# A change to a kernel

A Trainium2 kernel in raw Bass. Each change is traced through the code before it is run; then its result is given, and at the end why.

## The inputs

The reference program's inputs, by name, type and shape:

~~~text
x: float32 [12500, 48]
src: int32 [200000]
dst: int32 [200000]
edge_attr_32: float32 [200000, 32]
edge_attr_48: float32 [200000, 48]
L0_gnn_W1: float32 [128, 128]
L0_gnn_b1: float32 [128]
L0_gnn_W2: float32 [128, 48]
L0_gnn_b2: float32 [48]
L1_gnn_eps: float32 [1]
~~~

## The kernel

This version passes the check below. Parts that the changes do not touch are left out, as marked.

~~~python
from contextlib import ExitStack
import concourse.bass as bass
from concourse import mybir
F32 = mybir.dt.float32
BF16 = mybir.dt.bfloat16
I32 = mybir.dt.int32
U32 = mybir.dt.uint32
ALU = mybir.AluOpType
ACT = mybir.ActivationFunctionType
AX = mybir.AxisListType
N = 12500
D = 48
DE = 32
H = 128
E = 200000
P = 128
TILES = 4
GE = P * TILES
UNROLL = 4
WIN = 48
GROUPS = -(-E // GE)
ITERS = -(-GROUPS // UNROLL)
LAST = GROUPS - 1 - (ITERS - 1) * UNROLL
SLOTS = ITERS * UNROLL
EPAD = SLOTS * GE
HALVES = SLOTS // 2
CHUNKS = 10
CN = N // CHUNKS
CB = 10
NP = CN // CB
PAIRS = SLOTS // 2
PARTS = 3
HB = CB // 2
PIECES = 2 * CHUNKS
EARLY = CHUNKS - 1
NORM_ITER = ITERS - 1 - 2 * EARLY
ACCW = P * ITERS
XROWS = N + 1
TROWS = -(-(XROWS + P) // P) * P
NORM_EPS = 1e-5
SHARES = (range(0, CHUNKS // 2), range(CHUNKS // 2, CHUNKS))
ROUND = 1.5 * 2 ** 23
assert CHUNKS * NP * CB == N and NP <= P and ACCW >= N and ITERS <= P and CB * D <= GE and WIN + D + DE == P
assert UNROLL * GE + SLOTS * TILES + TROWS // P * D <= ACCW
def build(nc, x, xT, src_tiles, dst_tiles, dst_groups, e32, e48, w1, w2, b1, b2, eps, ident, iota, center, normed,
          src_rows, src_columns, places, earlier, spare, out):
    ctx = ExitStack()
    with ctx:
        def sb(name, shape, dt=F32):
            return ctx.enter_context(nc.sbuf_tensor(name, shape, dt))
        def pb(name, shape, dt=F32):
            return ctx.enter_context(nc.psum_tensor(name, shape, dt))
        def sem(name):
            return ctx.enter_context(nc.semaphore(name))
        def sems(name, n):
            return [sem(f"{name}{k}") for k in range(n)]
        x1_dram = nc.dram_tensor("x1_dram", (N, D), F32, kind="Internal").ap()
        table = [nc.dram_tensor(f"table{n}_dram", (TROWS, D), F32, kind="Internal").ap() for n in range(2)]
        ident_sb = sb("ident_sb", [P, P])
        iota_sb = sb("iota_sb", [P, WIN])
# ... lines 61 to 81 left out
        idx = sb("idx", [P, UNROLL, TILES], U32)
        edge = sb("edge", [P, UNROLL, TILES, P])
        e48_sb = sb("e48_sb", [P, UNROLL, TILES, D])
        x_win = sb("x_win", [D, UNROLL, WIN])
        w_edge = sb("w_edge", [P, UNROLL, H])
        edgeT = sb("edgeT", [P, 2, GE])
        hT = sb("hT", [H, 2, GE])
        pre1 = sb("pre1", [P, 2, TILES, D])
        msg = sb("msg", [P, 2, TILES, D])
        first_rows = sb("first_rows", [NP, 3, P], I32)
        src_row = sb("src_row", [NP, 2, P], I32)
        row_place = sb("row_place", [NP, P])
        places_sb = sb("places_sb", [NP, CHUNKS])
        at_place = sb("at_place", [NP, 2, CHUNKS, P], BF16)
        src_col = sb("src_col", [P, PAIRS], I32)
        col_place = sb("col_place", [P, PAIRS])
        col_rest = sb("col_rest", [P, PAIRS])
        picked = sb("picked", [P, CB, D])
        split_rest = sb("split_rest", [NP, 1, HB * D])
        acc = [sb("acc0", [P, ACCW]), sb("acc1", [P, ACCW])]
        x1_parts = (acc[0][0:NP, 0:N].rearrange("p (c n) -> p c n", c=CHUNKS)[:, :, 0:PARTS * CB * D // 2].bitcast(BF16)
                    .rearrange("p c (a n) -> p c a n", a=PARTS))
        dst_g = acc[1][0:ITERS, 0:UNROLL * GE].bitcast(I32)
        dst_t = acc[1][:, UNROLL * GE:UNROLL * GE + SLOTS * TILES].bitcast(I32)
        zero_table = acc[1][:, UNROLL * GE + SLOTS * TILES:UNROLL * GE + SLOTS * TILES + TROWS // P * D]
        staged = sb("staged", [D, CN])
        feats = sb("feats", [NP, PIECES, HB * D])
# ... lines 109 to 123 left out
        target = sb("target", [P, 1], U32)
        addend = sb("addend", [P, D])
        ps_t = [pb(f"ps_t{k}", [P, GE]) for k in range(2)]
        ps_h = [pb(f"ps_h{k}", [H, GE]) for k in range(2)]
        ps_a = pb("ps_a", [WIN, H])
        ps_m = pb("ps_m", [P, TILES, D])
        ps_s = pb("ps_s", [D, WIN])
        ps_nodes = pb("ps_nodes", [P, GE])
        ps_picked = [ps[:, 0:CB * D] for ps in ps_h]
        ps_row, ps_merged = ps_t[1][:, 0:P], ps_h[1][:, 0:D]
        s_dst_g = sem("s_dst_g")
        s_dst_t = sem("s_dst_t")
        s_ident = sem("s_ident")
        s_normed = sem("s_normed")
        s_const = sem("s_const")
        s_set = sem("s_set")
        s_table = sem("s_table")
        s_spread = sem("s_spread")
        s_wide = sem("s_wide")
        s_windows = sem("s_windows")
        s_n_wide = sem("s_n_wide")
        s_known = sem("s_known")
        s_prologue = sem("s_prologue")
        s_general = sem("s_general")
        s_passed = sem("s_passed")
        s_xT = sem("s_xT")
        s_x = sem("s_x")
        s_x1 = sem("s_x1")
        s_out = sem("s_out")
        N_CONST = 19
        def layer_sems(n):
            per_slot = {"idx": 2, "edges": 2, "window": UNROLL, "rows": UNROLL, "src_row": 2}
            counts = ("onehot", "awin", "stat", "trans", "edgeT", "pre", "h", "msgp", "sum", "msg", "seg", "acc",
                      "parts", "place", "places", "rest", "ten", "picked", "staged", "nodes",
                      "resid", "square", "var", "std", "rstd", "norm")
            return {**{w: sems(f"s{n}_{w}", k) for w, k in per_slot.items()}, **{w: sem(f"s{n}_{w}") for w in counts}}
        def general_sems(n):
            counts = ("zeroed", "table", "idx", "edges", "dst", "rows", "trans", "edgeT", "pre", "h", "msgp", "sum",
                      "msg", "row", "same", "merged", "addend", "added", "step")
            return {w: sem(f"g{n}_{w}") for w in counts}
        S0, S1 = layer_sems(0), layer_sems(1)
        G0, G1 = general_sems(0), general_sems(1)
        block = ctx.enter_context(nc.Block())
        def wait_group(eng, s, i, u, back=0):
            if isinstance(i, int) and UNROLL * i + u - back < 0:
                return
            eng.wait_ge(s, i * UNROLL + (u - back + 1))
        def wait_count(eng, s, h, per, n):
            if isinstance(h, int) and per * h + n <= 0:
                return
            eng.wait_ge(s, h * per + n)
        def peeled(eng, body, count):
            body(0)
            with eng.Fori(1, count) as i:
                body(i)
        def layer(eng, body):
            body(0, None)
            with eng.Fori(1, NORM_ITER) as i:
                body(i, None)
            with eng.Fori(0, EARLY) as c:
                for h in range(2):
                    body(c * 2 + (NORM_ITER + h), (c, h))
            body(ITERS - 1, None)
        def number(piece, after=0):
            return piece[0] * 2 + (piece[1] + after)
        def gathered(S, u):
            return TILES - 1 if S is S1 and u % 2 else TILES
        def groups_of(i):
            return range(LAST + 1 if last_iteration(i) else UNROLL)
        def first_iteration(i):
            return isinstance(i, int) and i == 0
        def last_iteration(i):
            return isinstance(i, int) and i == ITERS - 1
        def first_group(i, u):
            return first_iteration(i) and u == 0
        def last_group(i, u):
            return last_iteration(i) and u == LAST
        def by_width(eng, general, windowed):
            eng.wait_ge(s_known, 2)
            wide_groups = eng.value_load(n_wide_i[0:1, 0:1], min_val=0, max_val=SLOTS)
            with eng.If(wide_groups > 0):
                general()
            with eng.Else():
                windowed()
        def one(t, piece):
            return t[:, bass.ds(number(piece), 1)]
        def nodes_in_psum(piece):
            bank = ps_t[0] if isinstance(piece[0], int) and piece[1] else ps_nodes
            return bank[0:NP, 0:HB * D].unsqueeze(1)
        def chunks_of(nodes):
            return nodes.rearrange("p (c h) n -> p c (h n)", h=2)
        def by_chunk(sums):
            return sums[0:D, 0:N].rearrange("d (c n) -> d c n", c=CHUNKS)
        def by_node(dram):
            return dram.rearrange("(c p k) f -> p c (k f)", c=CHUNKS, p=NP)
        def store_chunk(sp, n, c):
            S, dram, nodes, done = ((S0, x1_dram, feats, s_x1), (S1, out, resid, s_out))[n]
            sp.wait_ge(S["norm"], number((c, 1), 1))
            sp.dma_start(by_node(dram)[:, bass.ds(c, 1)], chunks_of(nodes)[:, bass.ds(c, 1)]).then_inc(done, 16)
        @block.sync
        def _(sp):
            def load_idx(done, i, h, slot):
                sp.dma_start(idx[:, slot:slot + 2, :].rearrange("p g t -> p (g t)"),
                             src_tiles[:, bass.ds(i * (UNROLL * TILES) + h * 2 * TILES, 2 * TILES)]).then_inc(done, 16)
            def next_idx(S, gathered_in, i, h):
                for u in (2 * h, 2 * h + 1):
                    sp.wait_ge(S["rows"][u], gathered_in * (16 * gathered(S, u)) + 16 * gathered(S, u))
                load_idx(S["idx"][h], i, h, 2 * h)
            def load_e32(done, half, slot):
                sp.dma_start(edge[:, slot:slot + 2, :, 2 * D:P].rearrange("p g t f -> p (g t) f"),
                             e32[bass.ds(half, 1), :, :].rearrange("a p (t f) -> (a p) t f", f=DE)).then_inc(done, 16)
            def load_e48(done, half, slot):
                sp.dma_start(e48_sb[:, slot:slot + 2, :, :].rearrange("p g t f -> p (g t f)"),
                             e48[bass.ds(half, 1), :, :].rearrange("a p n -> (a p) n")).then_inc(done, 16)
            load_idx(S0["idx"][0], 0, 0, 0)
            sp.dma_start(dst_g, dst_groups).then_inc(s_dst_g, 16)
            load_idx(S0["idx"][1], 0, 1, 2)
            sp.dma_start(dst_t, dst_tiles).then_inc(s_dst_t, 16)
            def loads0(i, c):
                for u in groups_of(i):
# ... lines 244 to 249 left out
                    first = sp.value_load(base_row[0:1, bass.ds(i * UNROLL + u, 1)], min_val=0, max_val=N - WIN)
                    sp.dma_start(x_win[:, u, :], xT[:, bass.ds(first, WIN)]).then_inc(S0["window"][u], 16)
                if not last_iteration(i):
                    next_idx(S0, i, i + 1, 0)
                if c is not None:
                    store_chunk(sp, 0, c)
            def loads1(i, c):
                for h in range(2):
                    wait_group(sp, S1["sum"], i, 2 * h + 1, back=UNROLL)
                    load_e48(S1["edges"][h], i * 2 + h, 2 * h)
                    if not last_iteration(i):
                        sp.dma_start(src_row[:, h, :], src_rows[bass.ds(i * 2 + (h + 3), 1), :].to_broadcast([NP, P])).then_inc(S1["src_row"][h], 16)
                    if h == 0 and not first_iteration(i):
                        next_idx(S1, i - 1, i, 1)
                if first_iteration(i):
                    store_chunk(sp, 0, EARLY)
                if not last_iteration(i):
                    next_idx(S1, i, i + 1, 0)
                if c is not None:
                    store_chunk(sp, 1, c)
            def loads_and_stores(loads):
                with sp.Fori(1, NORM_ITER + 2) as i:
                    loads(i, None)
                with sp.Fori(0, EARLY - 1) as c:
                    loads(c * 2 + (NORM_ITER + 2), c)
                    loads(c * 2 + (NORM_ITER + 3), None)
                loads(ITERS - 1, EARLY - 1)
            def windowed():
                loads0(0, None)
                loads_and_stores(loads0)
                sp.wait_ge(S0["trans"], GROUPS)
                load_idx(S1["idx"][0], 0, 0, 0)
                load_idx(S1["idx"][1], 0, 1, 2)
                loads1(0, None)
                loads_and_stores(loads1)
                store_chunk(sp, 1, EARLY)
                sp.wait_ge(s_x1, 16 * CHUNKS)
                sp.wait_ge(s_out, 16 * CHUNKS)
            def general_layer(G, n):
                def loads(h):
                    wait_count(sp, G["added"], h, 32 * TILES, 0)
                    sp.dma_start(idx[:, 0:2, :].rearrange("p g t -> p (g t)"),
                                 src_tiles[:, bass.ds(h * 2 * TILES, 2 * TILES)]).then_inc(G["idx"], 16)
                    (load_e48 if n else load_e32)(G["edges"], h, 0)
                sp.wait_ge(G["zeroed"], 1)
                sp.dma_start(table[n].rearrange("(p r) f -> p (r f)", p=P), zero_table).then_inc(G["table"], 16)
                peeled(sp, loads, HALVES)
                sp.wait_ge(G["added"], 16 * TILES * SLOTS)
                sp.wait_ge(G["table"], 16)
                sp.dma_start(chunks_of(resid), by_node(table[n][0:N, :])).then_inc(G["table"], 16)
            def general():
                for u in range(UNROLL):
                    sp.wait_ge(S0["rows"][u], 16 * TILES)
                sp.dma_start(chunks_of(feats), by_node(x[0:N, :])).then_inc(s_x, 16)
                general_layer(G0, 0)
                for c in range(CHUNKS):
                    store_chunk(sp, 0, c)
                sp.wait_ge(s_x1, 16 * CHUNKS)
                general_layer(G1, 1)
                for c in range(CHUNKS):
                    store_chunk(sp, 1, c)
                sp.wait_ge(s_out, 16 * CHUNKS)
            by_width(sp, general, windowed)
        @block.gpsimd
        def _(pool):
            def gather(cols, rows_of, index, done):
                pool.indirect_dma_start(out=cols, out_offset=None, in_=rows_of,
                                        in_offset=bass.IndirectOffsetOnAxis(ap=index, axis=0)).then_inc(done, 16)
            def gathers(S, rows_of, read, i):
                for u in groups_of(i):
                    pool.wait_ge(S["idx"][u // 2], i * 16 + 16)
                    wait_group(pool, S[read], i, u, back=UNROLL)
                    pool.sem_inc(s_passed, 1)
                    for t in range(gathered(S, u)):
                        gather(edge[:, u, t, D:2 * D], rows_of, idx[:, u, t:t + 1], S["rows"][u])
            gathers(S0, x, "trans", 0)
            def windowed():
                def others(S, rows_of, read):
                    with pool.Fori(1, ITERS - 1) as i:
                        gathers(S, rows_of, read, i)
                    gathers(S, rows_of, read, ITERS - 1)
                others(S0, x, "trans")
                pool.wait_ge(s_x1, 16 * CHUNKS)
                gathers(S1, x1_dram, "sum", 0)
                others(S1, x1_dram, "sum")
            def general_layer(G, n):
                def steps(h):
                    for u in range(2):
                        pool.wait_ge(G["idx"], h * 16 + 16)
                        wait_count(pool, G["dst"], h, 2, u + 1)
                        pool.sem_inc(s_passed, 1)
# ... lines 341 to 352 left out
            def general():
                for u in range(UNROLL):
                    pool.wait_ge(S0["rows"][u], 16 * TILES)
                general_layer(G0, 0)
                pool.wait_ge(s_x1, 16 * CHUNKS)
                general_layer(G1, 1)
            by_width(pool, general, windowed)
        @block.scalar
        def _(act):
            act.dma_start(ident_sb[:, :], ident).then_inc(s_ident, 16)
            act.dma_start(normed_sb[:, :], normed).then_inc(s_normed, 16)
            for dst, src in ((iota_sb[:, :], iota), (w1_dst[:, :], w1[0:D, :]), (w2_sb[:, :], w2), (b1_sb[:, :], b1),
                             (places_sb[:, :], places), (src_col[:, :], src_columns),
                             (first_rows[:, 0, :], src_rows[0:1, :].to_broadcast([NP, P])),
                             (first_rows[:, 1, :], src_rows[1:2, :].to_broadcast([NP, P])),
                             (first_rows[:, 2, :], src_rows[2:3, :].to_broadcast([NP, P])),
                             (b2_sb[:, :], b2.to_broadcast([P, D])), (res_scale[:, :], eps.to_broadcast([P, 1])),
                             (center_sb[:, :], center), (w_full[:, :], w1), (earlier_sb[:, :], earlier),
                             (spare_sb[:, :], spare)):
                act.dma_start(dst, src).then_inc(s_const, 16)
            for u in range(UNROLL):
                act.dma_start(w_edge[D:P, u, :], w1[D:P, :]).then_inc(s_const, 16)
            act.dma_start(acc[0][0:D, 0:N], xT).then_inc(s_xT, 16)
            act.wait_ge(s_const, 16 * N_CONST)
            def squares(S, slot, centred):
                nc.scalar.activation(square[:, slot:slot + 1, :], centred, ACT.Square).then_inc(S["square"], 1)
            def deviations(S, c):
                act.wait_ge(S["var"], number(c, 1))
                nc.scalar.activation(one(std, c), one(var, c), ACT.Sqrt, bias=norm_eps[0:NP, :], scale=1.0 / D).then_inc(S["std"], 1)
            def squares_of_sums(n, S, c):
                act.wait_ge(S["resid" if n else "nodes"], number(c, 1))
                squares(S, c[1], one(resid, c) if n else nodes_in_psum(c))
            def norm_steps_after(n, S, i, c, u):
                if c is not None and c[1] == 0 and u == 0:
                    act.wait_ge(S["acc"], i * UNROLL)
                    nc.scalar.activation(staged[:, :].unsqueeze(1), by_chunk(acc[n])[:, bass.ds(c[0], 1), :],
                                         ACT.Copy).then_inc(S["staged"], 1)
            def steps0(i, c):
                for u in groups_of(i):
                    wait_group(act, S0["pre"], i, u, back=2)
                    wait_group(act, S0["trans"], i, u)
                    nc.scalar.activation(edgeT[:, u % 2, :], ps_t[u % 2][:, :], ACT.Copy).then_inc(S0["edgeT"], 1)
                    if c is not None and u == 2:
                        squares_of_sums(0, S0, c)
                    if c is not None and u == 3:
                        deviations(S0, c)
                    wait_group(act, S0["pre"], i, u, back=UNROLL)
                    wait_group(act, S0["awin"], i, u)
                    nc.scalar.activation(w_edge[0:WIN, u, :], ps_a[:, :], ACT.Copy).then_inc(S0["stat"], 1)
                    wait_group(act, S0["msgp"], i, u, back=2)
                    wait_group(act, S0["pre"], i, u)
                    nc.scalar.activation(hT[:, u % 2, :], ps_h[u % 2][:, :], ACT.Relu, bias=b1_sb[:, :]).then_inc(S0["h"], 1)
                    norm_steps_after(0, S0, i, c, u)
            def steps1(i, c):
                for u in groups_of(i):
                    if c is not None and u == 3:
                        squares_of_sums(1, S1, c)
                    wait_group(act, S1["seg"], i, u, back=2)
                    wait_group(act, S1["sum"], i, u)
                    nc.scalar.activation(msg[:, u % 2, :, :], pre1[:, u % 2, :, :], ACT.Relu).then_inc(S1["msg"], 1)
                    norm_steps_after(1, S1, i, c, u)
                    if c is not None and u == 3:
                        deviations(S1, c)
            def windowed():
                for n, S, steps in ((0, S0, steps0), (1, S1, steps1)):
                    layer(act, steps)
                    for h in range(2):
                        squares_of_sums(n, S, (EARLY, h))
                    for h in range(2):
                        deviations(S, (EARLY, h))
            def norm(S):
                for m in range(PIECES + 1):
                    if m < PIECES:
                        if m >= 2:
                            act.wait_ge(S["var"], m - 1)
                        act.wait_ge(S["resid"], m + 1)
                        squares(S, m % 2, one(resid, divmod(m, 2)))
                    if m >= 1:
                        deviations(S, divmod(m - 1, 2))
            def general_steps0(h):
                for u in range(2):
                    wait_count(act, G0["trans"], h, 2, u + 1)
                    nc.scalar.activation(edgeT[:, 0, :], ps_t[0][:, :], ACT.Copy).then_inc(G0["edgeT"], 1)
                    wait_count(act, G0["pre"], h, 2, u + 1)
                    nc.scalar.activation(hT[:, 0, :], ps_h[0][:, :], ACT.Relu, bias=b1_sb[:, :]).then_inc(G0["h"], 1)
            def general_steps1(h):
                for u in range(2):
                    wait_count(act, G1["sum"], h, 2, u + 1)
                    nc.scalar.activation(msg[:, 0, :, :], pre1[:, 0, :, :], ACT.Relu).then_inc(G1["msg"], 1)
            def general():
                peeled(act, general_steps0, HALVES)
                norm(S0)
                peeled(act, general_steps1, HALVES)
                norm(S1)
            act.wait_ge(s_set, 1)
            nc.scalar.activation(root_eps[:, :], norm_eps[:, :], ACT.Sqrt).then_inc(s_table, 1)
            act.wait_ge(s_table, 1)
            by_width(act, general, windowed)
        @block.tensor
        def _(pe):
# ... lines 453 to 460 left out
            def sum_messages(S, i, u, back):
                wait_group(pe, S["acc"], i, u, back=back + 1)
                wait_group(pe, S["msg"], i, u, back=back)
                v = (u - back) % UNROLL
                for t in range(TILES):
                    last = nc.tensor.matmul(ps_s[:, :], lhsT=msg[:, v % 2, t, :], rhs=edge[:, v, t, 0:WIN],
                                            start=(t == 0), stop=(t == TILES - 1))
                last.then_inc(S["seg"], 1)
            def output_layer(i, u, back):
                v = (u - back) % UNROLL
                wait_group(pe, S0["msg"], i, u, back=back + 1)
                wait_group(pe, S0["h"], i, u, back=back)
                for t in range(TILES):
                    last = nc.tensor.matmul(ps_m[:, t, :], lhsT=hT[:, v % 2, t * P:(t + 1) * P], rhs=w2_sb[:, :],
                                            start=True, stop=True)
                last.then_inc(S0["msgp"], 1)
            def steps0(i, c):
                for u in groups_of(i):
                    pe.wait_ge(S0["window"][u], i * 16 + 16)
                    wait_group(pe, S0["stat"], i, u, back=1)
                    pe.wait_ge(S0["edges"][u // 2], i * 16 + 16)
                    wait_group(pe, S0["onehot"], i, u)
                    wait_group(pe, S0["edgeT"], i, u, back=2)
                    pe.wait_ge(S0["rows"][u], i * (16 * TILES) + 16 * TILES)
                    for t in range(TILES):
                        last = nc.tensor.transpose(ps_t[u % 2][:, t * P:(t + 1) * P], edge[:, u, t, :], ident_sb[:, :])
                    last.then_inc(S0["trans"], 1)
                    nc.tensor.matmul(ps_a[:, :], lhsT=x_win[:, u, :], rhs=w1_dst[:, :], start=True, stop=True).then_inc(S0["awin"], 1)
                    if not first_group(i, u):
                        output_layer(i, u, 1)
                    wait_group(pe, S0["stat"], i, u)
                    wait_group(pe, S0["h"], i, u, back=2)
                    wait_group(pe, S0["edgeT"], i, u)
                    nc.tensor.matmul(ps_h[u % 2][:, :], lhsT=w_edge[:, u, :], rhs=edgeT[:, u % 2, :], start=True, stop=True).then_inc(S0["pre"], 1)
                    if not first_group(i, u):
                        sum_messages(S0, i, u, 1)
                    if c is not None and u == 1:
                        pe.wait_ge(S0["staged"], c[0] + 1)
                        to_nodes(S0, staged[:, :], c)
            def steps1(i, c):
                for u in groups_of(i):
                    wait_group(pe, S1["onehot"], i, u)
                    sum_messages(S1, i, u, 0)
                    if c is not None and u == 1:
                        pe.wait_ge(S1["staged"], c[0] + 1)
                        to_nodes(S1, staged[:, :], c)
                    if not last_iteration(i):
                        pick_rows(i * 2 + (u // 2 + 2), u // 2, SHARES[u % 2])
            def pick_rows(q, odd, chunks):
                if 0 in chunks:
                    pe.wait_ge(S1["places"], q + 1)
                for c in chunks:
                    for part in range(PARTS):
                        last = nc.tensor.matmul(ps_picked[odd], lhsT=at_place[:, odd, c, :], rhs=x1_parts[:, c, part, :],
                                                start=(c == 0 and part == 0), stop=(c == CHUNKS - 1 and part == PARTS - 1))
                if CHUNKS - 1 in chunks:
                    last.then_inc(S1["ten"], 1)
            def to_nodes(S, sums, c):
                for k in range(HB):
                    first = c[1] * HB + k
                    last = nc.tensor.matmul(nodes_in_psum(c)[:, 0, k * D:(k + 1) * D], lhsT=sums[:, first:first + (NP - 1) * CB + 1:CB],
                                            rhs=center_sb[:, :], start=True, stop=True)
                last.then_inc(S["nodes"], 1)
            def last_to_nodes(S, n):
                pe.wait_ge(S["acc"], GROUPS)
                for h in range(2):
                    to_nodes(S, acc[n][0:D, EARLY * CN:N], (EARLY, h))
            def windowed():
                layer(pe, steps0)
                output_layer(ITERS - 1, LAST + 1, 1)
                sum_messages(S0, ITERS - 1, LAST + 1, 1)
                last_to_nodes(S0, 0)
                pe.wait_ge(S0["parts"], 4 * PIECES)
                pick_rows(0, 0, range(CHUNKS))
                pick_rows(1, 1, range(CHUNKS))
                layer(pe, steps1)
                last_to_nodes(S1, 1)
            def merge_tiles(G, h, u):
                for t in range(TILES):
                    n = u * TILES + t
                    wait_count(pe, G["dst"], h, 2, u + 1)
                    wait_count(pe, G["same"], h, 2 * TILES, n)
                    nc.tensor.transpose(ps_row, dst_f[:, t:t + 1].to_broadcast([P, P]), ident_sb[:, :]).then_inc(G["row"], 1)
                    wait_count(pe, G["addend"], h, 2 * TILES, n)
                    wait_count(pe, G["msg"], h, 2, u + 1)
                    wait_count(pe, G["same"], h, 2 * TILES, n + 1)
                    nc.tensor.matmul(ps_merged, lhsT=same[:, :], rhs=msg[:, 0, t, :], start=True, stop=True).then_inc(G["merged"], 1)
            def general_steps0(h):
                for u in range(2):
                    pe.wait_ge(G0["edges"], h * 16 + 16)
                    wait_count(pe, G0["rows"], h, 64 * TILES, (u + 1) * 32 * TILES)
                    for t in range(TILES):
                        last = nc.tensor.transpose(ps_t[0][:, t * P:(t + 1) * P], edge[:, u, t, :], ident_sb[:, :])
                    last.then_inc(G0["trans"], 1)
                    wait_count(pe, G0["edgeT"], h, 2, u + 1)
                    nc.tensor.matmul(ps_h[0][:, :], lhsT=w_full[:, :], rhs=edgeT[:, 0, :], start=True, stop=True).then_inc(G0["pre"], 1)
                    wait_count(pe, G0["h"], h, 2, u + 1)
                    for t in range(TILES):
# ... lines 559 to 561 left out
            def general_steps1(h):
                for u in range(2):
                    merge_tiles(G1, h, u)
            def general():
                pe.wait_ge(s_known, 2)
                peeled(pe, general_steps0, HALVES)
                peeled(pe, general_steps1, HALVES)
            by_width(pe, general, windowed)
        @block.vector
        def _(dve):
            def linked(s):
                count = [0]
                def link(ins):
                    count[0] += 1
                    ins.then_inc(s, 1)
                    dve.wait_ge(s, count[0])
                return link
            link = linked(s_prologue)
# ... lines 580 to 588 left out
            nc.vector.tensor_tensor(spread[:, :, :], ident_sb[0:ITERS, 0:ITERS].unsqueeze(2).to_broadcast([ITERS, ITERS, UNROLL]),
                                    base[:, :].unsqueeze(1).to_broadcast([ITERS, ITERS, UNROLL]), ALU.mult).then_inc(s_spread, 1)
            dve.wait_ge(s_normed, 16)
            nc.vector.tensor_scalar(late[:, :], base[:, :], normed_sb[:, :], None, ALU.is_lt)
            link(nc.vector.tensor_reduce(high[:, :], by_group, AX.X, ALU.max))
            link(nc.vector.tensor_tensor(high[:, :], high[:, :], base[:, :], ALU.subtract))
            nc.vector.scalar_tensor_tensor(wide[:, :], high[:, :], float(WIN), late[:, :], ALU.is_ge, ALU.max).then_inc(s_wide, 1)
            dve.wait_ge(s_windows, 1)
            nc.vector.tensor_copy(base_row[:, :], ps_t[0][0:1, 0:SLOTS]).then_inc(s_known, 1)
            dve.wait_ge(s_n_wide, 1)
            link(nc.vector.tensor_reduce(n_wide[:, :], ps_t[1][0:1, 0:UNROLL], AX.X, ALU.add))
            nc.vector.tensor_copy(n_wide_i[:, :], n_wide[:, :]).then_inc(s_known, 1)
            dve.wait_ge(s_dst_t, 16)
            link(nc.vector.tensor_tensor(rel[:, :, :], dst_t.rearrange("p (g t) -> p g t", t=TILES),
                                         ps_t[0][:, 0:SLOTS].unsqueeze(2).to_broadcast([P, SLOTS, TILES]), ALU.subtract))
            dve.wait_ge(s_const, 16 * N_CONST)
            link(nc.vector.tensor_scalar(res_scale[:, :], res_scale[:, :], 2.0, None, ALU.add))
            def onehot(S, i, u, ahead=0):
                wait_group(dve, S["seg"], i, u, back=UNROLL - ahead)
                for t in range(TILES):
                    last = nc.vector.tensor_scalar(edge[:, (u + ahead) % UNROLL, t, 0:WIN], iota_sb[:, :],
                                                   rel[:, bass.ds(i * UNROLL + u + ahead, 1), t], None, ALU.is_equal)
                last.then_inc(S["onehot"], 1)
            def accumulate(S, n, i, u, back):
                first = dve.value_load(base_row[0:1, bass.ds(i * UNROLL + (u - back), 1)], min_val=0, max_val=N - WIN)
                wait_group(dve, S["acc"], i, u, back=back + 1)
                wait_group(dve, S["seg"], i, u, back=back)
                nc.vector.tensor_tensor(acc[n][0:D, bass.ds(first, WIN)], acc[n][0:D, bass.ds(first, WIN)], ps_s[:, :], ALU.add).then_inc(S["acc"], 1)
            def add_b2(done, slot):
                nc.vector.tensor_tensor(msg[:, slot, :, :], ps_m[:, :, :], b2_sb[:, :].unsqueeze(1).to_broadcast([P, TILES, D]),
                                        ALU.add).then_inc(done, 1)
            def offset_messages(i, u, back):
                wait_group(dve, S0["seg"], i, u, back=back + 2)
                wait_group(dve, S0["msgp"], i, u, back=back)
                add_b2(S0["msg"], (u - back) % 2)
            def steps0(i, c):
                nc.vector.tensor_copy(acc[1][0:D, bass.ds(i * P, P)], zeros[:, :])
                for u in groups_of(i):
                    if not last_group(i, u):
                        onehot(S0, i, u, ahead=1)
                    if not first_group(i, u):
                        offset_messages(i, u, 1)
                    norm_steps(S0, c, u, in_psum, feats)
                    if not first_group(i, u):
                        accumulate(S0, 0, i, u, 1)
            def tenths(ins, place, done, count):
                nc.vector.tensor_scalar(place, ins, 1.0 / CB, 0.5 / CB - 0.5, ALU.mult, ALU.add).then_inc(done, 1)
                dve.wait_ge(done, count)
                nc.vector.tensor_scalar(place, place, ROUND, None, ALU.add).then_inc(done, 1)
                dve.wait_ge(done, count + 1)
            def find_rests():
                done = S1["rest"]
                tenths(src_col[:, :], col_place[:, :], done, 1)
                nc.vector.tensor_scalar(col_rest[:, :], col_place[:, :], -ROUND, -float(CB), ALU.add, ALU.mult).then_inc(done, 1)
                dve.wait_ge(done, 3)
                nc.vector.tensor_tensor(col_rest[:, :], col_rest[:, :], src_col[:, :], ALU.add).then_inc(done, 1)
                dve.wait_ge(done, 4)
            def find_places(q, odd, row):
                if not isinstance(q, int) or q >= 2:
                    dve.wait_ge(S1["ten"], q - 1)
                tenths(row, row_place[:, :], S1["place"], q * 2 + 1)
                nc.vector.tensor_tensor(at_place[:, odd, :, :], row_place[:, :].unsqueeze(1).to_broadcast([NP, CHUNKS, P]),
                                        places_sb[:, :].unsqueeze(2).to_broadcast([NP, CHUNKS, P]), ALU.is_equal).then_inc(S1["places"], 1)
            def select_rows(q, odd, u):
                dve.wait_ge(S1["ten"], q + 1)
                nc.vector.scalar_tensor_tensor(picked[:, :, :], iota_sb[:, 0:CB].unsqueeze(2).to_broadcast([P, CB, D]),
                                               col_rest[:, bass.ds(q, 1)], ps_picked[odd].rearrange("p (k f) -> p k f", f=D),
                                               ALU.is_equal, ALU.mult).then_inc(S1["picked"], 1)
                dve.wait_ge(S1["picked"], q * 2 + 1)
                nc.vector.tensor_reduce(edge[:, u, TILES - 1, D:2 * D], picked[:, :, :].rearrange("p k f -> p f k"), AX.X,
                                        ALU.add).then_inc(S1["picked"], 1)
            def steps1(i, c):
                for u in groups_of(i):
                    if not last_group(i, u):
                        onehot(S1, i, u, ahead=1)
                    if u % 2 == 0 and u + 1 in groups_of(i):
                        select_rows(i * 2 + u // 2, u // 2, u + 1)
                    if u % 2 and not last_iteration(i):
                        dve.wait_ge(S1["src_row"][u // 2], i * 16 + 16)
                        find_places(i * 2 + (u // 2 + 3), (u // 2 + 1) % 2, src_row[:, u // 2, :])
                    if u % 2:
                        dve.wait_ge(S1["picked"], i * 4 + (2 * (u // 2) + 2))
                    wait_group(dve, S1["msg"], i, u, back=2)
                    dve.wait_ge(S1["edges"][u // 2], i * 16 + 16)
                    dve.wait_ge(S1["rows"][u], i * (16 * gathered(S1, u)) + 16 * gathered(S1, u))
                    nc.vector.tensor_tensor(pre1[:, u % 2, :, :], edge[:, u, :, D:2 * D], e48_sb[:, u, :, :], ALU.add).then_inc(S1["sum"], 1)
                    if not first_group(i, u):
                        accumulate(S1, 1, i, u, 1)
                    norm_steps(S1, c, u, in_resid, resid)
            def as_nodes(t):
                return t.rearrange("p c (k f) -> p (c k) f", f=D)
            def flat(t):
                return t.rearrange("p c k -> p (c k)")
            def over_features(t):
                return flat(t).unsqueeze(2).to_broadcast([NP, HB, D])
            def add_residual(S, c):
                dve.wait_ge(S["nodes"], number(c, 1))
                nc.vector.scalar_tensor_tensor(one(resid, c), one(feats, c), res_scale[0:NP, :], nodes_in_psum(c),
                                               ALU.mult, ALU.add).then_inc(S["resid"], 1)
            def sum_squares(S, c):
                dve.wait_ge(S["square"], number(c, 1))
                nc.vector.tensor_reduce(flat(one(var, c)), as_nodes(square[:, c[1]:c[1] + 1, :]), AX.X, ALU.add).then_inc(S["var"], 1)
            def divide(S, c, centred, nodes):
                dve.wait_ge(S["std"], number(c, 1))
                nc.vector.reciprocal(one(rstd, c), one(std, c)).then_inc(S["rstd"], 1)
                dve.wait_ge(S["rstd"], number(c, 1))
                nc.vector.tensor_tensor(as_nodes(one(nodes, c)), centred, over_features(one(rstd, c)), ALU.mult).then_inc(S["norm"], 1)
            def in_psum(c):
                return as_nodes(nodes_in_psum(c))
            def in_resid(c):
                return as_nodes(one(resid, c))
            def split(c):
                x1, rest, done = one(feats, c), split_rest[:, :, :], S0["parts"]
                part = [x1_parts[:, bass.ds(c[0], 1), a, c[1] * HB * D:(c[1] + 1) * HB * D] for a in range(PARTS)]
                dve.wait_ge(S0["norm"], number(c, 1))
                nc.vector.tensor_scalar(part[0], x1, 0.0, None, ALU.add).then_inc(done, 1)
                dve.wait_ge(done, number(c) * 4 + 1)
                nc.vector.tensor_tensor(rest, x1, part[0], ALU.subtract).then_inc(done, 1)
                dve.wait_ge(done, number(c) * 4 + 2)
                nc.vector.tensor_scalar(part[1], rest, 0.0, None, ALU.add).then_inc(done, 1)
                dve.wait_ge(done, number(c) * 4 + 3)
                nc.vector.tensor_tensor(part[2], rest, part[1], ALU.subtract).then_inc(done, 1)
            def norm_steps(S, c, u, centred, nodes):
                if c is not None and u == 2 and S is S1:
                    add_residual(S, c)
                if c is not None and u == (2 if S is S0 else 3):
                    sum_squares(S, c)
                if c is not None and u == 3:
                    divide(S, c, centred(c), nodes)
                    if nodes is feats:
                        split(c)
            def windowed():
                onehot(S0, 0, 0)
                dve.wait_ge(s_xT, 16)
                layer(dve, steps0)
                offset_messages(ITERS - 1, LAST + 1, 1)
                accumulate(S0, 0, ITERS - 1, LAST + 1, 1)
                onehot(S1, 0, 0)
                for h in range(2):
                    sum_squares(S0, (EARLY, h))
                for h in range(2):
                    divide(S0, (EARLY, h), in_psum((EARLY, h)), feats)
                find_places(0, 0, first_rows[:, 0, :])
                for h in range(2):
                    split((EARLY, h))
                find_places(1, 1, first_rows[:, 1, :])
                find_rests()
                find_places(2, 0, first_rows[:, 2, :])
                layer(dve, steps1)
                accumulate(S1, 1, ITERS - 1, LAST + 1, 1)
                dve.wait_ge(S1["ten"], PAIRS)
                dve.wait_ge(S1["places"], PAIRS + 1)
                for h in range(2):
                    add_residual(S1, (EARLY, h))
                for h in range(2):
                    sum_squares(S1, (EARLY, h))
                for h in range(2):
                    divide(S1, (EARLY, h), in_resid((EARLY, h)), resid)
            def general_layer(G, S, n, link):
                per_half = [0]
                def steps(h):
                    count = [0]
                    def step(ins):
                        count[0] += 1
                        ins.then_inc(G["step"], 1)
                        wait_count(dve, G["step"], h, per_half[0], count[0])
                    for u in range(2):
                        dst_of = dst_t[:, bass.ds(h * (2 * TILES) + u * TILES, TILES)]
                        if n == 0:
                            step(nc.vector.tensor_scalar(dst_idx[:, :], dst_of, 0.0, None, ALU.add))
                        nc.vector.tensor_scalar(dst_f[:, :], dst_of, 0.0, None, ALU.add).then_inc(G["dst"], 1)
                        if n == 0:
                            wait_count(dve, G["msgp"], h, 2, u + 1)
                            add_b2(G["msg"], 0)
                        else:
                            dve.wait_ge(G["edges"], h * 16 + 16)
                            wait_count(dve, G["rows"], h, 32 * TILES, (u + 1) * 16 * TILES)
                            nc.vector.tensor_tensor(pre1[:, 0, :, :], edge[:, u, :, D:2 * D], e48_sb[:, u, :, :], ALU.add).then_inc(G["sum"], 1)
                        for t in range(TILES):
# ... lines 768 to 781 left out
                def center(c):
                    r, f, m = one(resid, c), one(feats, c), one(mean, c)
                    if n == 0:
                        link(nc.vector.tensor_tensor(r, r, f, ALU.add))
                    else:
                        link(nc.vector.scalar_tensor_tensor(r, f, res_scale[0:NP, :], r, ALU.mult, ALU.add))
                    link(nc.vector.tensor_reduce(flat(m), as_nodes(r), AX.X, ALU.add))
                    link(nc.vector.tensor_scalar(m, m, 1.0 / D, None, ALU.mult))
                    nc.vector.tensor_tensor(as_nodes(r), as_nodes(r), over_features(m), ALU.subtract).then_inc(S["resid"], 1)
# ... lines 791 to 800 left out
            def general():
                link = linked(s_general)
                dve.wait_ge(s_x, 16)
                dve.wait_ge(s_xT, 16)
                general_layer(G0, S0, 0, link)
                dve.wait_ge(s_x1, 16 * CHUNKS)
                general_layer(G1, S1, 1, link)
            by_width(dve, general, windowed)
def kernel(**inputs):
# ... lines 810 to 814 left out
    def padded_rows(a, rows, fill):
        out = np.full((rows,) + a.shape[1:], fill, a.dtype)
        out[:a.shape[0]] = a
        return out
    def by_halves(a):
        f = a.shape[1]
        a = padded_rows(a, EPAD, 0).reshape(HALVES, 2, P, TILES * f)
        return np.ascontiguousarray(a.transpose(0, 2, 1, 3)).reshape(HALVES, P, 2 * TILES * f)
    def by_tiles(a, fill):
        a = padded_rows(a, EPAD, fill).reshape(SLOTS, P, TILES)
        return np.ascontiguousarray(a.transpose(1, 0, 2)).reshape(P, SLOTS * TILES)
    picked_src = np.ascontiguousarray(by_tiles(src, 0).reshape(P, PAIRS, 2, TILES)[:, :, 1, TILES - 1])
    arrays = {
# ... lines 828 to 840 left out
        "iota": np.tile(np.arange(WIN, dtype=np.float32), (P, 1)),
# ... lines 842 to 850 left out
    args = [nc.dram_tensor(k, a.shape, mybir.dt.from_np(a.dtype), kind="ExternalInput").ap() for k, a in arrays.items()]
    out = nc.dram_tensor("out", (N, D), F32, kind="ExternalOutput").ap()
# ... lines 853 to 855 left out
~~~

## The check

Each version is built for the chip and then run in the instruction-level simulator with its race detector on. The run must end, and the outputs must be finite and agree with the reference within bounds. A version can fail by a data race, a semaphore race, a deadlock, NaN or inf, wrong values, a read of memory that it has not written, or a refusal by the build. The simulator fills memory that was never written with NaN and refuses most reads of bytes that still belong to an earlier tile.

## Change 1, to the kernel above

~~~diff
--- before.py
+++ after.py
@@ -88,15 +88,13 @@
         hT = sb("hT", [H, 2, GE])
         pre1 = sb("pre1", [P, 2, TILES, D])
         msg = sb("msg", [P, 2, TILES, D])
-        first_rows = sb("first_rows", [NP, 3, P], I32)
-        src_row = sb("src_row", [NP, 2, P], I32)
-        row_place = sb("row_place", [NP, P])
         places_sb = sb("places_sb", [NP, CHUNKS])
         at_place = sb("at_place", [NP, 2, CHUNKS, P], BF16)
         src_col = sb("src_col", [P, PAIRS], I32)
-        col_place = sb("col_place", [P, PAIRS])
+        col_place = sb("col_place", [P, PAIRS + 1])
         col_rest = sb("col_rest", [P, PAIRS])
-        picked = sb("picked", [P, CB, D])
+        place_col = sb("place_col", [P, 2])
+        picked = sb("picked", [P, D, CB])
         split_rest = sb("split_rest", [NP, 1, HB * D])
         acc = [sb("acc0", [P, ACCW]), sb("acc1", [P, ACCW])]
         x1_parts = (acc[0][0:NP, 0:N].rearrange("p (c n) -> p c n", c=CHUNKS)[:, :, 0:PARTS * CB * D // 2].bitcast(BF16)
@@ -130,6 +128,7 @@
         ps_s = pb("ps_s", [D, WIN])
         ps_nodes = pb("ps_nodes", [P, GE])
         ps_picked = [ps[:, 0:CB * D] for ps in ps_h]
+        ps_place = [ps_t[1][0:NP, k * P:(k + 1) * P] for k in range(2)]
         ps_row, ps_merged = ps_t[1][:, 0:P], ps_h[1][:, 0:D]
         s_dst_g = sem("s_dst_g")
         s_dst_t = sem("s_dst_t")
@@ -150,11 +149,11 @@
         s_x = sem("s_x")
         s_x1 = sem("s_x1")
         s_out = sem("s_out")
-        N_CONST = 19
+        N_CONST = 16
         def layer_sems(n):
-            per_slot = {"idx": 2, "edges": 2, "window": UNROLL, "rows": UNROLL, "src_row": 2}
+            per_slot = {"idx": 2, "edges": 2, "window": UNROLL, "rows": UNROLL}
             counts = ("onehot", "awin", "stat", "trans", "edgeT", "pre", "h", "msgp", "sum", "msg", "seg", "acc",
-                      "parts", "place", "places", "rest", "ten", "picked", "staged", "nodes",
+                      "parts", "column", "row", "places", "ten", "picked", "staged", "nodes",
                       "resid", "square", "var", "std", "rstd", "norm")
             return {**{w: sems(f"s{n}_{w}", k) for w, k in per_slot.items()}, **{w: sem(f"s{n}_{w}") for w in counts}}
         def general_sems(n):
@@ -257,8 +256,6 @@
                 for h in range(2):
                     wait_group(sp, S1["sum"], i, 2 * h + 1, back=UNROLL)
                     load_e48(S1["edges"][h], i * 2 + h, 2 * h)
-                    if not last_iteration(i):
-                        sp.dma_start(src_row[:, h, :], src_rows[bass.ds(i * 2 + (h + 3), 1), :].to_broadcast([NP, P])).then_inc(S1["src_row"][h], 16)
                     if h == 0 and not first_iteration(i):
                         next_idx(S1, i - 1, i, 1)
                 if first_iteration(i):
@@ -363,9 +360,6 @@
             act.dma_start(normed_sb[:, :], normed).then_inc(s_normed, 16)
             for dst, src in ((iota_sb[:, :], iota), (w1_dst[:, :], w1[0:D, :]), (w2_sb[:, :], w2), (b1_sb[:, :], b1),
                              (places_sb[:, :], places), (src_col[:, :], src_columns),
-                             (first_rows[:, 0, :], src_rows[0:1, :].to_broadcast([NP, P])),
-                             (first_rows[:, 1, :], src_rows[1:2, :].to_broadcast([NP, P])),
-                             (first_rows[:, 2, :], src_rows[2:3, :].to_broadcast([NP, P])),
                              (b2_sb[:, :], b2.to_broadcast([P, D])), (res_scale[:, :], eps.to_broadcast([P, 1])),
                              (center_sb[:, :], center), (w_full[:, :], w1), (earlier_sb[:, :], earlier),
                              (spare_sb[:, :], spare)):
@@ -403,8 +397,14 @@
                     wait_group(act, S0["pre"], i, u)
                     nc.scalar.activation(hT[:, u % 2, :], ps_h[u % 2][:, :], ACT.Relu, bias=b1_sb[:, :]).then_inc(S0["h"], 1)
                     norm_steps_after(0, S0, i, c, u)
+            def place_column(q, odd):
+                if not isinstance(q, int) or q >= 2:
+                    act.wait_ge(S1["row"], q - 1)
+                nc.scalar.activation(place_col[:, odd:odd + 1], col_place[:, bass.ds(q, 1)], ACT.Copy).then_inc(S1["column"], 1)
             def steps1(i, c):
                 for u in groups_of(i):
+                    if u % 2 == 0 and not last_iteration(i):
+                        place_column(i * 2 + (u // 2 + 3), (u // 2 + 1) % 2)
                     if c is not None and u == 3:
                         squares_of_sums(1, S1, c)
                     wait_group(act, S1["seg"], i, u, back=2)
@@ -420,6 +420,9 @@
                         squares_of_sums(n, S, (EARLY, h))
                     for h in range(2):
                         deviations(S, (EARLY, h))
+                    if n == 0:
+                        for q in range(3):
+                            place_column(q, q % 2)
             def norm(S):
                 for m in range(PIECES + 1):
                     if m < PIECES:
@@ -505,7 +508,14 @@
                         pe.wait_ge(S1["staged"], c[0] + 1)
                         to_nodes(S1, staged[:, :], c)
                     if not last_iteration(i):
+                        if u % 2 == 0:
+                            place_row(i * 2 + (u // 2 + 3), (u // 2 + 1) % 2)
                         pick_rows(i * 2 + (u // 2 + 2), u // 2, SHARES[u % 2])
+            def place_row(q, odd):
+                if not isinstance(q, int) or q >= 2:
+                    pe.wait_ge(S1["places"], q - 1)
+                pe.wait_ge(S1["column"], q + 1)
+                nc.tensor.transpose(ps_place[odd], place_col[:, odd:odd + 1].to_broadcast([P, NP]), ident_sb[:, :]).then_inc(S1["row"], 1)
             def pick_rows(q, odd, chunks):
                 if 0 in chunks:
                     pe.wait_ge(S1["places"], q + 1)
@@ -530,8 +540,11 @@
                 output_layer(ITERS - 1, LAST + 1, 1)
                 sum_messages(S0, ITERS - 1, LAST + 1, 1)
                 last_to_nodes(S0, 0)
+                place_row(0, 0)
+                place_row(1, 1)
                 pe.wait_ge(S0["parts"], 4 * PIECES)
                 pick_rows(0, 0, range(CHUNKS))
+                place_row(2, 0)
                 pick_rows(1, 1, range(CHUNKS))
                 layer(pe, steps1)
                 last_to_nodes(S1, 1)
@@ -603,6 +616,12 @@
                                          ps_t[0][:, 0:SLOTS].unsqueeze(2).to_broadcast([P, SLOTS, TILES]), ALU.subtract))
             dve.wait_ge(s_const, 16 * N_CONST)
             link(nc.vector.tensor_scalar(res_scale[:, :], res_scale[:, :], 2.0, None, ALU.add))
+            places = col_place[:, 0:PAIRS]
+            link(nc.vector.memset(col_place[:, :], 0.0))
+            link(nc.vector.tensor_scalar(places, src_col[:, :], 1.0 / CB, 0.5 / CB - 0.5, ALU.mult, ALU.add))
+            link(nc.vector.tensor_scalar(places, places, ROUND, None, ALU.add))
+            link(nc.vector.tensor_scalar(col_rest[:, :], places, -ROUND, -float(CB), ALU.add, ALU.mult))
+            link(nc.vector.tensor_tensor(col_rest[:, :], col_rest[:, :], src_col[:, :], ALU.add))
             def onehot(S, i, u, ahead=0):
                 wait_group(dve, S["seg"], i, u, back=UNROLL - ahead)
                 for t in range(TILES):
@@ -631,32 +650,20 @@
                     norm_steps(S0, c, u, in_psum, feats)
                     if not first_group(i, u):
                         accumulate(S0, 0, i, u, 1)
-            def tenths(ins, place, done, count):
-                nc.vector.tensor_scalar(place, ins, 1.0 / CB, 0.5 / CB - 0.5, ALU.mult, ALU.add).then_inc(done, 1)
-                dve.wait_ge(done, count)
-                nc.vector.tensor_scalar(place, place, ROUND, None, ALU.add).then_inc(done, 1)
-                dve.wait_ge(done, count + 1)
-            def find_rests():
-                done = S1["rest"]
-                tenths(src_col[:, :], col_place[:, :], done, 1)
-                nc.vector.tensor_scalar(col_rest[:, :], col_place[:, :], -ROUND, -float(CB), ALU.add, ALU.mult).then_inc(done, 1)
-                dve.wait_ge(done, 3)
-                nc.vector.tensor_tensor(col_rest[:, :], col_rest[:, :], src_col[:, :], ALU.add).then_inc(done, 1)
-                dve.wait_ge(done, 4)
-            def find_places(q, odd, row):
+            def find_places(q, odd):
                 if not isinstance(q, int) or q >= 2:
                     dve.wait_ge(S1["ten"], q - 1)
-                tenths(row, row_place[:, :], S1["place"], q * 2 + 1)
-                nc.vector.tensor_tensor(at_place[:, odd, :, :], row_place[:, :].unsqueeze(1).to_broadcast([NP, CHUNKS, P]),
+                dve.wait_ge(S1["row"], q + 1)
+                nc.vector.tensor_tensor(at_place[:, odd, :, :], ps_place[odd].unsqueeze(1).to_broadcast([NP, CHUNKS, P]),
                                         places_sb[:, :].unsqueeze(2).to_broadcast([NP, CHUNKS, P]), ALU.is_equal).then_inc(S1["places"], 1)
             def select_rows(q, odd, u):
                 dve.wait_ge(S1["ten"], q + 1)
-                nc.vector.scalar_tensor_tensor(picked[:, :, :], iota_sb[:, 0:CB].unsqueeze(2).to_broadcast([P, CB, D]),
+                nc.vector.scalar_tensor_tensor(picked[:, :, :].rearrange("p f k -> p k f"),
+                                               iota_sb[:, 0:CB].unsqueeze(2).to_broadcast([P, CB, D]),
                                                col_rest[:, bass.ds(q, 1)], ps_picked[odd].rearrange("p (k f) -> p k f", f=D),
                                                ALU.is_equal, ALU.mult).then_inc(S1["picked"], 1)
                 dve.wait_ge(S1["picked"], q * 2 + 1)
-                nc.vector.tensor_reduce(edge[:, u, TILES - 1, D:2 * D], picked[:, :, :].rearrange("p k f -> p f k"), AX.X,
-                                        ALU.add).then_inc(S1["picked"], 1)
+                nc.vector.tensor_reduce(edge[:, u, TILES - 1, D:2 * D], picked[:, :, :], AX.X, ALU.add).then_inc(S1["picked"], 1)
             def steps1(i, c):
                 for u in groups_of(i):
                     if not last_group(i, u):
@@ -664,8 +671,7 @@
                     if u % 2 == 0 and u + 1 in groups_of(i):
                         select_rows(i * 2 + u // 2, u // 2, u + 1)
                     if u % 2 and not last_iteration(i):
-                        dve.wait_ge(S1["src_row"][u // 2], i * 16 + 16)
-                        find_places(i * 2 + (u // 2 + 3), (u // 2 + 1) % 2, src_row[:, u // 2, :])
+                        find_places(i * 2 + (u // 2 + 3), (u // 2 + 1) % 2)
                     if u % 2:
                         dve.wait_ge(S1["picked"], i * 4 + (2 * (u // 2) + 2))
                     wait_group(dve, S1["msg"], i, u, back=2)
@@ -728,12 +734,11 @@
                     sum_squares(S0, (EARLY, h))
                 for h in range(2):
                     divide(S0, (EARLY, h), in_psum((EARLY, h)), feats)
-                find_places(0, 0, first_rows[:, 0, :])
+                find_places(0, 0)
                 for h in range(2):
                     split((EARLY, h))
-                find_places(1, 1, first_rows[:, 1, :])
-                find_rests()
-                find_places(2, 0, first_rows[:, 2, :])
+                find_places(1, 1)
+                find_places(2, 0)
                 layer(dve, steps1)
                 accumulate(S1, 1, ITERS - 1, LAST + 1, 1)
                 dve.wait_ge(S1["ten"], PAIRS)
~~~

### Trace

1. The diff, hunk by hunk.
- Buffers: `first_rows`, `src_row`, `row_place` go; `col_place` grows to `[P, PAIRS + 1]`; `place_col [P, 2]` is new; `picked` becomes `[P, D, CB]`.
- PSUM: `ps_place[k] = ps_t[1][0:NP, k*P:(k+1)*P]`, k = 0, 1.
- Semaphores: `N_CONST` 19 to 16; `src_row`, `place`, `rest` go; `column`, `row` come.
- SP `loads1`: the `src_row` DMA goes.
- ACT prologue: three `first_rows` DMAs go.
- ACT: `place_column` copies a `col_place` column to `place_col`, at even u of `steps1` and for q = 0..2 after layer 0.
- PE: `place_row` transposes `place_col` into `ps_place`.
- DVE prologue: memset and four linked ops fill `col_place`, `col_rest`.
- DVE: `find_places` reads `ps_place`; `select_rows` writes `picked` permuted; the `src_row` wait goes.

2. Constants. GE = 512, GROUPS = 391, ITERS = 98, LAST = 390 − 388 = 2, SLOTS = 392, PAIRS = 196, NP = 125, CB = 10.

3. Does `N_CONST` match? The tuple held 15 DMAs plus 4 for `w_edge`: 19. Removing three leaves 12 + 4 = 16, so `16 * N_CONST` = 256 is the full count.

4. Are the indices in bounds? In `steps1`, q = 2i + 3 at u = 0 (slot 1) and 2i + 4 at u = 2 (slot 0). For i = 0: q = 3, 4. For i = 50: 103, 104. For i = 96, the last that places: 195, 196. Column 196 exists in `[P, 197]` and is written by `memset(col_place[:, :], 0.0)`. Slot equals q % 2 throughout. `column`, `row` and `places` each end at 197, which equals `dve.wait_ge(S1["places"], PAIRS + 1)`.

5. Is `col_place` written before ACT reads it? The DVE ops follow `dve.wait_ge(s_const, ...)`, and each `link` makes DVE wait for completion. ACT's `place_column(0, 0)` follows `deviations(S0, (EARLY, 1))`, which waits on `S0["var"]` = 20, raised by a DVE instruction issued after those link waits. The write is ordered. The general path only gains the same linked ops.

6. `place_col` reuse. `place_column(q)` overwrites the slot read by `place_row(q − 2)`. It waits `S1["row"] >= q − 1`, and `place_row(q − 2)` brings `row` to q − 1. PE's read waits `column >= q + 1`. Both directions are closed, and the earlier ACT write of the slot is covered through the same chain.

7. Operands. The transpose takes fp32 `[128, 125]` broadcast from SBUF and writes `[125, 128]` fp32: columns 0..127 or 128..255, bytes 0..1023 of a 2 KiB bank. `find_places` has one PSUM input, the allowed maximum. `picked` written as `p k f` and reduced over the innermost k gives `[P, D]`, the same sum as before. The value at `ps_place[n, e]` is `col_place[e, q]`, the rounded tenth of the source of edge e. Whether `src_columns` is the transpose of `src_rows` is set in left-out lines of `kernel`.

8. First write into `ps_t[1]` after layer 0. Its last layer-0 reader is ACT's `edgeT` copy of group 389. PE waited `S0["edgeT"]` through group 390 before its last `ps_h` matmul, so `place_row(0, 0)` comes after it. `nodes_in_psum` uses `ps_nodes` or `ps_t[0]`, not `ps_t[1]`.

9. Is there a cycle? Prologue: PE `place_row(0)` needs `column >= 1`; ACT gives it after the deviations, which need DVE `sum_squares`, which need PE's `last_to_nodes`, all earlier. DVE `find_places(0)` waits `row >= 1`, then splits; PE `place_row(1)` needs only `column >= 2`, then waits `parts`. `place_row(2)` needs `places >= 1` and `column >= 3` (ACT waits `row >= 1`). `pick_rows(1)` needs `places >= 2`. `find_places(2)` needs `ten >= 1`, `row >= 3`. All are met in turn.
Loop, i = 0: ACT `place_column(3)` needs `row >= 2`, already met. PE at u = 0 does `place_row(3)` (`places >= 2`), then `pick_rows(2)` (`places >= 3`). DVE at u = 1 does `find_places(3)` needing `row >= 4`; PE reaches that after `sum_messages` of u = 0, which needs DVE's `sum` of u = 0 and ACT's `msg`, both earlier. At u = 2, ACT `place_column(4)` needs `row >= 3`; PE `place_row(4)` needs `places >= 3`. Middle and last trips shift by 2i. No wait depends on a later instruction.

10. Same bytes in `ps_place`. `place_row(q)` overwrites the half read by `find_places(q − 2)`; `pe.wait_ge(S1["places"], q − 1)` is that reader's increment. `find_places(q)` waits `row >= q + 1`. By address, both hazards are covered.

11. Same bank. Both halves are columns of the single tensor `ps_t[1]`, `[P, 512]` fp32, exactly one 2 KiB bank, and both cover partitions 0..124, all four quadrants. The Trainium skill, page "PSUM — Partial Sum Buffer", states that two engines on one bank and quadrant at once collide even at disjoint columns, and that the guard must be by bank and quadrant, not by address. Is PE's write of one half ordered against DVE's read of the other?
- `place_row(1, 1)`: q = 1, so no `places` wait; it waits only `column >= 2`. ACT's `place_column(1, 1)` has no wait on DVE. DVE's `find_places(0, 0)` starts reading half 0 once `row >= 1`. PE's second transpose into half 1 is released by ACT's next copy. DVE does not wait for `row >= 2` before that read, and PE does not wait for `places >= 1`. Neither access precedes the other: an unordered PE write and DVE read in bank `ps_t[1]`.
- `place_row(2, 0)` waits `places >= 1` only, while `find_places(1, 1)` reads half 1 after the splits. PE passes `parts >= 80` and `pick_rows(0)`; DVE starts `find_places(1)` right after the last split. Again unordered.
- `place_row(3, 1)` at i = 0 waits `places >= 2`; the other half is read by `find_places(2)`. `sum_messages` waited `msg >= 1`, after DVE's `sum`, issued later than `find_places(2)` in the DVE queue but with no wait on its completion; this one is at best indirectly covered, and so are later trips.
This is raw Bass, so no scheduler adds a bank dependency.

12. Removed waits. `dve.wait_ge(S1["src_row"]...)` guarded only the removed buffer. The waits inside `tenths` also drained earlier DVE work before the `at_place` write. `at_place[:, odd]` was last read by PE `pick_rows(q − 2)`, still covered by `ten >= q − 1`, and its earlier DVE write is covered through `places` and `ten`. `picked`: the reduce of pair q is waited on at odd u before the next `select_rows` writes. With `find_rests` moved, `col_rest` is complete by the last `link`.

13. `ps_picked` reuse. `pick_rows(q)` waits `places >= q + 1`; `find_places(q)` is issued at u = 1 or 3, and `select_rows(q − 2)` ran before it with an inner `picked` wait. That chain is unchanged.

14. Weighing. Counts, bounds, operand shapes and progress all close. The remaining fault is step 11: `place_row(1, 1)` writes bank `ps_t[1]` with nothing ordering it against `find_places(0, 0)` reading the same bank and quadrants. The missing order holds on every schedule and is met right after layer 0, before any value could go wrong. The forecast is a PSUM bank conflict reported as a data race; a pass follows only if the detector judges by bytes alone.

Verdict before the run: it fails with a data race (chance of passing: 22 in 100).

### Result

The version failed with a data race.

~~~text
PsumBankConflict: PSUM bank conflict (core 0): DVE READ(ps_t1) and the earlier PE WRITE(ps_t1) both use PSUM bank 1, partitions 0-31, and nothing orders them: the earlier instruction is PE instruction #5578 and engine DVE is only synchronized with PE instructions through #5577.
Prior Instruction I-3432 :  PE Matmult wait:S[s1_column]>=2 out=[dt.float32@ps_t1_set+128:[[512, 125], [1, 128]]] in=[dt.float32@ident_sb_set:[[128, 128], [1, 128]], dt.float32@place_col_set+1:[[2, 128], [0, 125]]] start_tensor_calc=True stop_tensor_calc=True is_transpose=True tile_size=(128, 128) tile_position=(0, 0)  update:S[s1_row]++1
Current Instruction I-6454 : DVE TensorTensor wait:S[s1_row]>=1 out=[dt.bfloat16@at_place_set:[[2560, 125], [1, 1280]]] in=[dt.float32@ps_t1_set:[[512, 125], [0, 10], [1, 128]], dt.float32@places_sb_set:[[10, 125], [1, 10], [0, 128]]] op=AluOpType.is_equal  update:S[s1_places]++1
~~~

## Trying a fix

Step 11 found this fault: PE I-3432, waiting only `s1_column` >= 2, is `place_row(1, 1)`; DVE I-6454, waiting `s1_row` >= 1, is `find_places(0, 0)`, in bank 1. `place_row(q, odd)` must wait for `find_places(q - 1)`, hence `places` >= q from q = 1 on, including `place_row(2, 0)`.

~~~diff
--- before.py
+++ after.py
@@ -513,6 +513,6 @@
                         pick_rows(i * 2 + (u // 2 + 2), u // 2, SHARES[u % 2])
             def place_row(q, odd):
-                if not isinstance(q, int) or q >= 2:
-                    pe.wait_ge(S1["places"], q - 1)
+                if not isinstance(q, int) or q >= 1:
+                    pe.wait_ge(S1["places"], q)
                 pe.wait_ge(S1["column"], q + 1)
                 nc.tensor.transpose(ps_place[odd], place_col[:, odd:odd + 1].to_broadcast([P, NP]), ident_sb[:, :]).then_inc(S1["row"], 1)
~~~

Each transpose into `ps_t[1]` now follows the preceding `find_places` read, and each read waits for its own `row` count, so the bank alternates. The new risk is a cycle: `find_places(0, 0)` and `find_places(1, 1)` need only earlier PE work, and in the loop the `pick_rows` after `place_row` already waits for the same count. A second fault hidden behind this one, in the removed waits or left-out lines, is the larger doubt. Chance of passing: 85 in 100.

The patched version passed the check.

The run confirms that the check passes with `places >= q` from q = 1 on; the patched version was not run on a chip. The patch cures the fault. It gives up the overlap of `place_row(1, 1)` with `find_places(0, 0)` and of `place_row(2, 0)` with `find_places(1, 1)`. In the loop the next `pick_rows` already waited for the same count.

## Why change 1 failed

The rule comes from the Trainium skill, "PSUM — Partial Sum Buffer": two engines on one bank and quadrant collide even at disjoint columns. Before the change, `tenths` kept the places in SBUF, in `row_place`, and layer 1 of the windowed path used `ps_t[1]` for nothing. On a chip, overlap would raise `PSUM_COLLISION` and likely corrupt the read (not run).

The trace in hindsight. Step 11 decided it: its first bullet names the pair in the message. Step 13 is false in its order: `find_places(q)` at u = 1 or 3 is issued before `select_rows(q - 2)`, not after it (`find_places(2i + 3)` at u = 1, `select_rows(2i + 1)` at u = 2), so `places >= q + 1` does not guard the reuse of `ps_picked`. That reuse is ordered by `sum_messages`, which runs before `pick_rows` in the same `u` and waits for `msg`, hence for the DVE `sum` issued after that `select_rows`. The forecast did not rest on step 13.

The result settles step 14's doubt: for two engines' accesses in PSUM, the detector judges by bank and quadrant, not by bytes. Step 11's second pair and its doubt about `place_row(3, 1)` were not reached; in the patched version `places >= 2` and `places >= 3` order them directly. Step 7 left the relation of `src_columns` to `src_rows` to left-out lines of `kernel`; the patched version, which differs only in a wait, shows that the values agree with the reference in the simulator.

To carry over. When a raw Bass change double-buffers a PSUM result as two column ranges of one tensor, check whether both ranges lie in one 2 KiB bank and quadrant. If they do, test each engine's accesses of one slot against every other engine's accesses of the other slot, not only against those of the same bytes.
